# A change to a kernel

A Trainium2 kernel in raw Bass. Each change is traced through the code before it is run; then its result is given, and at the end why.

## The inputs

From the reference program:

~~~python
kernel_name = 'mk_adaln_ffn_d2_seqx_r4_4a1fcb'
~~~

The reference program's inputs, by name, type and shape:

~~~text
x: float32 [16, 256, 256]
itok_B_0_2: int32 [16]
itok_B_0_30: int32 [16]
L0_cond_W1: float32 [256, 64]
L0_cond_b1: float32 [64]
L0_cond_v: float32 [64]
L0_ffn_wg: float32 [32, 256]
L0_ffn_w1: float32 [32, 256, 256]
L0_ffn_w2: float32 [32, 256, 256]
L0_ffn_w3: float32 [32, 256, 256]
L0_ffn_sw1: float32 [256, 256]
L0_ffn_sw2: float32 [256, 256]
L0_ffn_sw3: float32 [256, 256]
L1_cond_W: float32 [32, 256, 256]
L1_cond_b: float32 [32, 256]
L1_ffn_ln1_g: float32 [256]
L1_ffn_ln1_b: float32 [256]
L1_ffn_Wqkv: float32 [256, 768]
L1_ffn_Wproj: float32 [256, 256]
L1_ffn_ln2_g: float32 [256]
L1_ffn_ln2_b: float32 [256]
L1_ffn_Wgate: float32 [256, 8]
L1_ffn_W1: float32 [8, 256, 1024]
L1_ffn_b1: float32 [8, 1024]
L1_ffn_W2: float32 [8, 1024, 256]
L1_ffn_b2: float32 [8, 256]
~~~

## The kernel

This version passes the check below. Parts that the changes do not touch are left out, as marked.

~~~python
from contextlib import ExitStack
import numpy as np
import concourse.bass as bass
from concourse import mybir
F32 = mybir.dt.float32
BF16 = mybir.dt.bfloat16
F32R = mybir.dt.float32r
I32 = mybir.dt.int32
U32 = mybir.dt.uint32
ALU = mybir.AluOpType
ACT = mybir.ActivationFunctionType
AX = mybir.AxisListType
P = 128
B, T, D = 16, 256, 256
N = B * T
NT = N // P
TB = T // P
DC = D // P
A0 = 64
E0, K0, G0, KG0 = 32, 4, 8, 4
CAP0 = int(1.25 * N * K0 / E0)
S0 = E0 * CAP0
# ... lines 23 to 26 left out
H, HD = 16, 16
HP = 32
HG = P // HP
NG = H // HG
EPS = 1e-5
NEG = -1e30
class Mark:
    def __init__(self, sem, value):
        self.sem, self.value = sem, value
class Queue:
    def __init__(self, new_sem, name):
        self.new_sem, self.name = new_sem, name
        self.steps, self.seen, self.last = [], {}, None
    def stage(self, what):
        self.sem, self.count = self.new_sem(f"{self.name}_{what}"), 0
    def wait(self, *marks):
        for m in marks:
            if m is not None and self.seen.get(id(m.sem), 0) < m.value:
                self.seen[id(m.sem)] = m.value
                self.steps.append(lambda e, m=m: e.wait_ge(m.sem, m.value))
    def run(self, fn, *marks):
        self.wait(*marks)
        self.steps.append(fn)
    def mark(self, fn, *marks):
        self.wait(*marks)
        self.count += 1
        self.last = Mark(self.sem, self.count)
        self.steps.append(lambda e, s=self.sem: fn(e).then_inc(s, 1))
        return self.last
    def chain(self, fn, *marks):
        return self.mark(fn, self.last, *marks)
    def play(self, engine):
        for step in self.steps:
            step(engine)
class Lane:
    def __init__(self, sem):
        self.sem, self.count = sem, 0
    def dma(self, queue, fn, *marks):
        queue.wait(*marks)
        self.count += 16
        queue.steps.append(lambda e: fn(e).then_inc(self.sem, 16))
        return Mark(self.sem, self.count)
def wide(ap, axis, shape):
    return ap.unsqueeze(axis).broadcast_to(shape)
def shape_constants():
    p = np.arange(P)
    ident = np.eye(P, dtype=np.float32)
    before = (p[:, None] < p[None, :]).astype(np.float32)
# ... lines 75 to 87 left out
    small = np.concatenate([
        np.tile(np.arange(G0), (P, 1)), np.tile(np.arange(E0), (P, 1)),
        np.tile(np.arange(E0) * CAP0 - S0, (P, 1)), np.tile(np.arange(E1) * CAP1 - S1, (P, 1)),
# ... lines 91 to 98 left out
def bass_adaln_ffn(nc, io, out, debug=None):
    ctx = ExitStack()
    with ctx:
        return _build(nc, ctx, io, out, debug)
def _build(nc, ctx, io, out, debug):
    def sem(name):
        return ctx.enter_context(nc.semaphore(name))
    def lanes(name, n):
        return [Lane(sem(f"{name}{i}")) for i in range(n)]
    def sb(name, shape, dt=F32, scope=ctx):
        return scope.enter_context(nc.sbuf_tensor(name, shape, dt))
    pe, act, dve, pool, sp = (Queue(sem, n) for n in ("pe", "act", "dve", "pool", "sp"))
    engines = [pe, act, dve, pool]
    def stage(name):
        for q in engines:
            q.stage(name)
    def meet(*queues):
        ends = [q.last for q in queues]
        for q in queues:
            q.wait(*ends)
    stage("pool0")
    PS = ctx.enter_context(nc.psum_tensor("banks", [P, 8, 512], F32))
    pooled = nc.dram_tensor("pooled", (N, D), F32, kind="Internal").ap()
    table0 = nc.dram_tensor("table0", (S0, 1), U32, kind="Internal").ap()
    done0 = nc.dram_tensor("done0", (S0 + 1, D), F32, kind="Internal").ap()
    normed = nc.dram_tensor("normed", (N + 1, D), F32, kind="Internal").ap()
    table1 = nc.dram_tensor("table1", (S1, 2), F32, kind="Internal").ap()
    X = sb("X", [P, NT, D])
    BIG = sb("BIG", [P, DC * N])
    XFT = BIG[:, :].rearrange("p (c n) -> p c n", c=DC)
    ident = sb("ident", [P, P])
    before = sb("before", [P, P])
# ... lines 131 to 154 left out
    def load_x(q, w):
        x_ready[q] = x_in[q].dma(sp, lambda e: e.dma_start(
            X[:, q * 8:q * 8 + w, :], x_v[:, q * 8:q * 8 + w, :]))
# ... lines 158 to 186 left out
    NXF = 4
    xf_out = lanes("xf_out", NXF)
    XF = sb("XF", [P, NXF, TB, D], scope=s)
# ... lines 190 to 224 left out
    M = {}
    def transposes(bank, src, waits):
        for c in range(DC):
            for t in range(TB):
                fn = lambda e, c=c, t=t: e.transpose(PS[:, bank, c * T + t * P:c * T + (t + 1) * P],
                                                     src(t)[:, c * P:(c + 1) * P], ident[:, :])
                if c == DC - 1 and t == TB - 1:
                    return pe.mark(fn, *waits)
                pe.run(fn, *waits)
    def bank2(bank, n=T):
        return PS[:, bank, :].rearrange("p (a n) -> p a n", n=n)
    def p_transpose(b):
        m = transposes(0, lambda t: X[:, TB * b + t, :], [c_base, x_ready[b // 4], M.get(("xT", b - 1))])
        M["xT", b] = act.mark(lambda e: e.activation(xT[:, b % 2, :, :], bank2(0), ACT.Copy), m, M.get(("hid", b - 2)))
    def p_hidden(b):
        for c in range(DC):
            fn = lambda e, c=c: e.matmul(PS[0:A0, 1, 0:T], w1c[:, c, :], xT[:, b % 2, c, :], start=(c == 0), stop=(c == DC - 1))
            if c < DC - 1:
                pe.run(fn, M["xT", b], M.get(("aT", b - 1)), c_cond)
        M["hid", b] = m = pe.mark(fn)
        M["aT", b] = act.mark(lambda e: e.activation(aT[:, b % 2, :], PS[0:A0, 1, 0:T], ACT.Tanh, bias=b1c[:, 0:1]),
                              m, c_cond, M.get(("sc", b - 2)))
    def p_mask(b):
        i = b % 2
        dve.mark(lambda e: e.scalar_tensor_tensor(mask[:, i, :, :], poolc[:, 1, :, :], kind[:, 0, b:b + 1],
                                                  poolc[:, 0, :, :], ALU.mult, ALU.add), M.get(("msc", b - 2)))
        M["mask", b] = dve.chain(lambda e: e.scalar_tensor_tensor(mask[:, i, :, :], poolc[:, 2, :, :], kind[:, 1, b:b + 1],
                                                                  mask[:, i, :, :], ALU.mult, ALU.add))
    def p_scores(b):
        i = b % 2
        M["sc", b] = m = pe.mark(lambda e: e.matmul(PS[:, 2, 0:T], vb[:, :], aT[:, i, :], start=True, stop=True),
                                 M["aT", b], m_vb, M.get(("msc", b - 1)))
        M["msc", b] = dve.mark(lambda e: e.tensor_tensor(msc[:, i, :, :], mask[:, i, :, :], wide(PS[:, 2, 0:T], 1, [P, TB, T]),
                                                         ALU.add), m, M["mask", b], M.get(("exp", b - 2)))
        m = dve.chain(lambda e: e.tensor_reduce(nmax[:, i, :], msc[:, i, :, :], AX.X, ALU.max, negate=True))
        for c in range(TB):
            m2 = act.mark(lambda e, c=c: e.activation(pr[:, i, c, :], msc[:, i, c, :], ACT.Exp, bias=nmax[:, i, c:c + 1],
                                                      accum_out=psum_[:, i, c:c + 1]), m, M.get(("prT_pe", b - 2)),
                          M.get(("pinv", b - 2)))
        M["exp", b] = m2
    def p_turn(b):
        i = b % 2
        m = None
        for lc in range(TB):
            for jc in range(TB):
                fn = lambda e, lc=lc, jc=jc: e.transpose(PS[:, 3, lc * T + jc * P:lc * T + (jc + 1) * P],
                                                         pr[:, i, jc, lc * P:(lc + 1) * P], ident[:, :])
                if lc == TB - 1 and jc == TB - 1:
                    m = pe.mark(fn)
                else:
                    pe.run(fn, M["exp", b], M.get(("prT", b - 1)))
        M["prT_pe", b] = m
# ... lines 277 to 279 left out
    def p_mix(b):
        i = b % 2
        for jc in range(TB):
            for lc in range(TB):
                fn = lambda e, jc=jc, lc=lc: e.matmul(PS[:, 4, jc * D:(jc + 1) * D], prT[:, i, lc, jc * P:(jc + 1) * P],
                                                      X[:, TB * b + lc, :], start=(lc == 0), stop=(lc == TB - 1))
                if jc == TB - 1 and lc == TB - 1:
                    M["mix", b] = m = pe.mark(fn)
                else:
                    pe.run(fn, M["prT", b], M.get(("XF", b - 1)))
        M["XF", b] = dve.mark(lambda e: e.tensor_tensor(XF[:, b % NXF, :, :], bank2(4), wide(pinv[:, i, :], 2, [P, TB, D]),
# ... lines 291 to 293 left out
    def p_turn_back(b):
        m = transposes(5, lambda t: XF[:, b % NXF, t, :], [M["XF", b], M.get(("XFT", b - 1))])
        M["XFT_pe", b] = m
        M["XFT", b] = act.mark(lambda e: e.activation(XFT[:, :, b * T:(b + 1) * T], bank2(5), ACT.Copy), m)
    R = 4
    class Router:
# ... lines 300 to 315 left out
        def choose(self, g, logits, m_logits):
            E, K, t0 = self.E, self.K, g * R
            S3 = [P, R, E]
            dve.chain(lambda e: e.tensor_reduce(self.nm[:, :], logits, AX.X, ALU.max, negate=True), m_logits)
            m = dve.chain(lambda e: e.tensor_tensor(self.sh[:, :, :], logits, wide(self.nm[:, :], 2, S3), ALU.add))
            m = act.mark(lambda e: e.activation(self.ex[:, :, :], self.sh[:, :, :], ACT.Exp), m)
            M["choose_free" + self.tag] = dve.last
            dve.wait(m)
            cand = self.ex
            if self.groups:
                G = self.groups
                dve.mark(lambda e: e.tensor_reduce(self.gs[:, :, :], self.ex[:, :, :].rearrange("p r (g k) -> p r g k", g=G),
                                                   AX.X, ALU.max))
                for r in range(R):
                    dve.chain(lambda e, r=r: e.max(self.gv[:, r, :], self.gs[:, r, :]))
                for r in range(R):
                    dve.chain(lambda e, r=r: e.max_index(self.gi[:, r, :], self.gv[:, r, :], self.gs[:, r, :]))
                dve.chain(lambda e: e.tensor_copy(self.gf[:, :, :], self.gi[:, :, :]))
                dve.chain(lambda e: e.tensor_tensor(self.ghit[:, :, :, :], wide(wide(iota[:, 0:G], 1, [P, R, G]), 2, [P, R, KG0, G]),
                                                    wide(self.gf[:, :, 0:KG0], 3, [P, R, KG0, G]), ALU.is_equal))
                dve.chain(lambda e: e.tensor_reduce(self.gk[:, :, :], self.ghit[:, :, :, :].rearrange("p r k g -> p r g k"),
                                                    AX.X, ALU.add))
                dve.chain(lambda e: e.tensor_scalar(self.gm[:, :, :], self.gk[:, :, :], -1.0, None, ALU.add))
                v4 = lambda a: a[:, :, :].rearrange("p r (g k) -> p r g k", g=G)
                SG = [P, R, G, E // G]
                dve.chain(lambda e: e.tensor_tensor(v4(self.cand), v4(self.ex), wide(self.gk[:, :, :], 3, SG), ALU.mult))
                dve.chain(lambda e: e.tensor_tensor(v4(self.cand), v4(self.cand), wide(self.gm[:, :, :], 3, SG), ALU.add))
                cand = self.cand
            for r in range(R):
                dve.chain(lambda e, r=r: e.max(self.tv[:, r, :], cand[:, r, :]))
            for r in range(R):
                dve.chain(lambda e, r=r: e.max_index(self.ti[:, r, :], self.tv[:, r, :], cand[:, r, :]))
            dve.chain(lambda e: e.tensor_copy(self.tf[:, :, :], self.ti[:, :, :]))
            S4 = [P, R, K, E]
            dve.chain(lambda e: e.tensor_tensor(self.hit[:, :, :, :], wide(wide(iota[:, 0:E], 1, S3), 2, S4),
                                                wide(self.tf[:, :, 0:K], 3, S4), ALU.is_equal))
            m_sel = dve.chain(lambda e: e.tensor_reduce(self.sel[:, :, :], self.hit[:, :, :, :].rearrange("p r k e -> p r e k"),
                                                        AX.X, ALU.add), M.get(("rank" + self.tag, g - 1)))
            m_cum = dve.chain(lambda e: e.tensor_copy(self.cum[:, 0, :], self.cum[:, R, :]))
            for r in range(R):
                m_cum = dve.chain(lambda e, r=r: e.tensor_tensor(self.cum[:, r + 1, :], self.cum[:, r, :], self.sel[:, r, :], ALU.add))
            M["sel" + self.tag, g] = m_cum
            dve.mark(lambda e: e.tensor_reduce(self.den[:, :], self.ex[:, :, :], AX.X, ALU.add))
            if self.groups:
                dve.mark(lambda e: e.tensor_reduce(self.top[:, :], self.tv[:, :, 0:K], AX.X, ALU.add))
                dve.chain(lambda e: e.scalar_tensor_tensor(self.den[:, :], self.den[:, :], 1e-9, self.top[:, :], ALU.mult, ALU.add))
            dve.chain(lambda e: e.reciprocal(self.den[:, :], self.den[:, :]))
            M["w" + self.tag, g] = dve.chain(lambda e: e.tensor_tensor(
                self.weights[:, t0:t0 + R, :], self.tv[:, :, 0:K], wide(self.den[:, :], 2, [P, R, K]), ALU.mult))
# ... lines 365 to 384 left out
    GB = R // TB
    scat0 = Lane(sem("scat0"))
    def p_logits(b):
        for t in range(TB):
            r = (TB * b + t) % R
            for c in range(DC):
# ... lines 391 to 393 left out
                if t == TB - 1 and c == DC - 1:
                    M["lg", b] = pe.mark(fn)
                else:
                    pe.run(fn, M["XFT", b], M.get("choose_free0"))
        if b % GB == GB - 1:
            router0.choose(b // GB, PS[:, 6, 0:R * E0].rearrange("p (r e) -> p r e", r=R), M["lg", b])
    def p_dispatch(b):
        if b % GB != GB - 1:
            return
        g = b // GB
        router0.rank(g, 7)
        for bb in range(b - GB + 1, b + 1):
            for t in range(TB):
                for k in range(K0):
                    M["scat0"] = scat0.dma(pool, lambda e, bb=bb, t=t, k=k: e.indirect_dma_start(
                        table0, bass.IndirectOffsetOnAxis(ap=slot0[:, TB * bb + t, k:k + 1], axis=0),
                        token[:, TB * bb + t:TB * bb + t + 1].bitcast(U32), None, bounds_check=S0 - 1, oob_is_err=False),
                        M["slot0", g], filled0, c_base)
# ... lines 412 to 429 left out
    NXE = 3
    CH = 512
    NCH = N // CH
# ... lines 433 to 442 left out
    def split(hi, lo, x, hi_marks, lo_marks=()):
        m_hi = act.mark(lambda e: e.activation(hi, x, ACT.Copy), *hi_marks)
        m_lo = dve.mark(lambda e: e.tensor_tensor(lo, x, hi.bitcast(F32), ALU.subtract), m_hi, *lo_marks)
        return m_hi, m_lo
    def product(o, a, b, start, stop, marked, *waits):
        for k, (i, j) in enumerate(((0, 0), (0, 1), (1, 0))):
            fn = lambda e, k=k, i=i, j=j: e.matmul(o, a[i], b[j], start=start and k == 0, stop=stop and k == 2,
                                                   skip_group_check=True)
            if marked and k == 2:
                return pe.mark(fn)
            pe.run(fn, *waits)
    parts = [(0, k) for k in range(NCH)] + [(n + 1, 0) for n in range(E0)]
    NPT = len(parts)
    W0, U, Dn = {}, {}, {}
    def load_w0(j):
        names = ("L0_ffn_sw1", "L0_ffn_sw3", "L0_ffn_sw2") if j == 0 else ("L0_ffn_w1", "L0_ffn_w3", "L0_ffn_w2")
        for i, name in enumerate(names):
            src = io[name] if j == 0 else io[name][j - 1]
            W0[j] = w_in[j % NW0].dma(sp, lambda e, i=i, src=src: e.dma_start(
                w0[:, j % NW0, i, :].rearrange("p (c f) -> p c f", c=DC), src.rearrange("(c p) f -> p c f", p=P)),
                *[M.get(("w_split", j - NW0, q)) for q in range(3)])
    def split_w(j, i):
        if j > E0:
            return
        flat = lambda t: t[:, j % 2, i, :, :].rearrange("p c f -> p (c f)")
        free = Dn.get(j - 2) if i == 2 else U.get(j - 2)
        _, M["w_split", j, i] = split(flat(hi_w), flat(lo_w), w0[:, j % NW0, i, :], [W0[j], free])
    for j in range(NW0):
# ... lines 471 to 473 left out
    XE, O = {}, {}
    def load_xe(n):
        for i in range(NS0):
            XE[n] = xe_in[n % NXE].dma(pool, lambda e, i=i: e.indirect_dma_start(
                xe[:, n % NXE, i, :], None, pooled, bass.IndirectOffsetOnAxis(ap=idx0[:, n, i:i + 1], axis=0)),
                m_idx0, *all_stored, M.get(("turned", n - NXE)))
    TURN, OUT = 4, 6
    t_free, o_free, free_h, hidden_free = [None] * 2, [None] * 2, [None] * 2, [None] * 2
    def tokens_x(k):
        i = k % 2
        for c in range(DC):
            _, M["x", k, c] = split(
                hi_x[:, i, c * CH:(c + 1) * CH], lo_x[:, i, c * CH:(c + 1) * CH], XFT[:, c, k * CH:(k + 1) * CH],
                [M.get(("up", k - 2))])
# ... lines 488 to 506 left out
    def up_unit(pt, hc, q, w):
        j, i = parts[pt][0], unit[0] % 2
        unit[0] += 1
        width = CH if j == 0 else CAP0
        for k in range(2):
            for c in range(DC):
# ... lines 513 to 522 left out
        def finish():
            dst = (slice(None), pt % 2, hc, slice(q * w, (q + 1) * w))
            _, M["h", pt, hc, q] = split(hi_h[dst], lo_h[dst], hidden[:, i, 0:w],
                                                            [m2, M.get(("down", pt - 2))])
            hidden_free[i] = M["h", pt, hc, q]
        flush()
        waiting.append(finish)
        M["up", pt] = U[j] = m
    def flush():
        while waiting:
            waiting.pop(0)()
    def down_pair(pt, u):
        j = parts[pt][0]
        n_tiles = (CH if j == 0 else CAP0) // P
        tiles = range(2 * u, min(2 * u + 2, n_tiles))
        if not tiles:
# ... lines 539 to 547 left out
        if j == 0:
            tt = parts[pt][1] * n_tiles + 2 * u
            o_free[u % 2] = dve.mark(lambda e: e.tensor_tensor(X[:, tt:tt + 2, :], X[:, tt:tt + 2, :], bank2(bank), ALU.add), m)
        else:
            n = j - 1
            o_free[u % 2] = M["res", n, u] = dve.mark(lambda e: e.tensor_copy(
                res[:, n % 2, 2 * u:2 * u + w, :], PS[:, bank, 0:w * D].rearrange("p (a n) -> p a n", n=D)), m, O.get(n - 2))
        M["down", pt] = Dn[j] = m
    def store_res(n):
        O[n] = res_out[n % 2].dma(sp, lambda e: e.dma_start(
            done0[n * CAP0:(n + 1) * CAP0, :].rearrange("(p s) d -> p s d", p=P), res[:, n % 2, :, :]),
            *[M["res", n, u] for u in range(3)])
    for i in range(3):
        split_w(0, i)
    load_w0(NW0)
    tokens_x(0)
    for n in range(2):
        load_xe(n)
    for pt in range(NPT + 1):
        if pt < NPT:
            j, k = parts[pt]
            if j:
                for h in range(4):
                    up_unit(pt, h // 2, h % 2, CAP0 // 2)
                    if h < 2:
                        split_w(j + 1, h)
                if j + 1 < E0:
                    load_xe(j + 1)
            else:
                for h in range(2):
                    up_unit(pt, h, 0, CH)
                    if k == NCH - 1:
                        split_w(1, h)
        flush_now = pt >= NPT - 1
        if flush_now:
            flush()
        nxt = pt + 1
        turning = nxt < NPT and parts[nxt][0] > 0
        if turning:
            turn_xe(parts[nxt][0] - 1, range(2))
        elif nxt < NPT:
            tokens_x(nxt)
        if pt > 0:
            down_pair(pt - 1, 0)
        if turning:
            turn_xe(parts[nxt][0] - 1, range(2, 3))
        if pt > 0:
            down_pair(pt - 1, 1)
            down_pair(pt - 1, 2)
            if parts[pt - 1][0]:
                store_res(parts[pt - 1][0] - 1)
        if pt < NPT and (j or k == NCH - 1):
            split_w(j + 1, 2)
            if j + 1 + NW0 <= E0:
                load_w0(j + 1 + NW0)
    all_done0 = [O[E0 - 2], O[E0 - 1]]
    layer0.close()
    stage("attn")
    meet(pe, act, dve, pool)
    region = ExitStack()
    ctx.enter_context(region)
    s = region
    ends = (pe.last, act.last, dve.last, pool.last)
    for q in (sp, pool, act, dve):
        q.wait(*ends, *all_done0)
    NGA = 2
    G0b = sb("G0b", [P, NGA, TB, K0, D], scope=s)
    WS = sb("WS", [P, 2, DC, D], scope=s)
    BS = sb("BS", [P, 2, D], scope=s)
    wqkv = sb("wqkv", [P, DC, 3 * D], scope=s)
    wproj = sb("wproj", [P, DC, D], scope=s)
    wgate = sb("wgate", [P, DC, E1], scope=s)
    lng = sb("lng", [P, 4, DC], scope=s)
    ropec = sb("ropec", [P, TB, 2, 2, HD // 2], scope=s)
    causal_f = sb("causal_f", [P, P], scope=s)
    causal = sb("causal", [P, HG, P], BF16, scope=s)
    ident_b = sb("ident_b", [P, P], BF16, scope=s)
    x1T = sb("x1T", [P, DC, T], scope=s)
    XC = sb("XC", [P, 3, TB, D], scope=s)
    st = sb("st", [P, 2, TB, 6], scope=s)
    mv = sb("mv", [P, 2, TB, 2], scope=s)
    ve = sb("ve", [P, 2, TB], scope=s)
    rs = sb("rs", [P, 2, TB], scope=s)
    xn = sb("xn", [P, TB, D], scope=s)
    hT1 = sb("hT1", [P, DC, T], scope=s)
    NP_ = 4
    QK = sb("QK", [P, TB, 2, H, NP_, HD], F32R, s)
    VP = sb("VP", [P, 2, TB, H, HP], scope=s)
    rm = sb("rm", [P, 2, 2, 2, H, HD], scope=s)
    HQ = P // (NP_ * HD)
    qT = sb("qT", [P, NG, HG // HQ, T], F32R, s)
    kT = sb("kT", [P, NG, HG // HQ, T], F32R, s)
    NPN = 2
    smax = sb("smax", [P, NPN, 2 * HG], scope=s)
    PN = sb("PN", [P, NPN, 3, 512], scope=s)
    PT = sb("PT", [P, NPN, 3, 512], scope=s)
    oT = sb("oT", [P, 2, NG, T], scope=s)
    rsum = sb("rsum", [P, TB, H], scope=s)
    at = sb("at", [P, TB, H, HD], scope=s)
    atT = sb("atT", [P, DC, T], scope=s)
    XR = sb("XR", [P, 2, TB, D], scope=s)
    NXN = 2
    XN2 = sb("XN2", [P, NXN, TB, D], scope=s)
    h2T = atT
    lgs = sb("lgs", [P, R * E1], scope=s)
    router1 = Router(region, "1", E1, K1, 0, CAP1, base1, w_pick1, slot1)
    gat0 = lanes("gat0_", NGA)
    ws_in = lanes("ws_in", 2)
    scat1 = Lane(sem("scat1"))
    xn_out = lanes("xn_out", NXN)
    base_out = Lane(sem("base_out"))
    attn_in = Lane(sem("attn_in"))
    out_v = out.rearrange("b (c p) d -> p (b c) d", p=P)
    for dst, src in ((causal_f[:, :], io["c_causal"]),
                     (wqkv[:, :, :], io["L1_ffn_WqkvT"].rearrange("(c p) f -> p c f", p=P)),
                     (wproj[:, :, :], io["L1_ffn_Wproj"].rearrange("(c p) f -> p c f", p=P)),
                     (wgate[:, :, :], io["L1_ffn_Wgate"].rearrange("(c p) f -> p c f", p=P)),
                     (lng[:, :, :], io["ln_cols"]), (ropec[:, :, :, :, :], io["c_rope"])):
        c_attn = attn_in.dma(sp, lambda e, d=dst, s_=src: e.dma_start(d, s_))
    W_all = io["L1_cond_W"].rearrange("c i o -> (c i) o")
    w1e_in = lanes("w1e_in", 2)
    W1E = {}
    def load_w1e(n, *marks):
        v = BIG[:, (n % 2) * N:(n % 2 + 1) * N]
        w1e_in[n % 2].dma(sp, lambda e: e.dma_start(v[:, 0:DC * F1].rearrange("p (c f) -> p c f", c=DC),
                                                    io["L1_ffn_W1"][n].rearrange("(c p) f -> p c f", p=P)), *marks)
        W1E[n] = w1e_in[n % 2].dma(sp, lambda e: e.dma_start(v[:, DC * F1:].rearrange("p (c f) -> p c f", f=D),
                                                             io["L1_ffn_W2"][n].rearrange("(c p) f -> p c f", p=P)))
    load_w1e(0)
    load_w1e(1)
    errands = []
    def run_errands(n):
        for _ in range(min(n, len(errands))):
            errands.pop(0)()
    def gather(b):
        def result(t, k):
            M["g0", b] = gat0[b % NGA].dma(pool, lambda e: e.indirect_dma_start(
                G0b[:, b % NGA, t, k, :], None, done0,
                bass.IndirectOffsetOnAxis(ap=slot0[:, TB * b + t, k:k + 1], axis=0)), M.get(("comb", b - NGA)), fill_end)
        def matrix(c):
            ws_in[b % 2].dma(pool, lambda e: e.indirect_dma_start(
                WS[:, b % 2, c, :], None, W_all, bass.IndirectOffsetOnAxis(ap=cat_row[:, b, c:c + 1], axis=0)),
                M.get(("xc_pe", b - 2)))
        def bias():
            M["ws", b] = ws_in[b % 2].dma(pool, lambda e: e.indirect_dma_start(
                BS[:, b % 2, :], None, io["L1_cond_b"], bass.IndirectOffsetOnAxis(ap=cat_id[:, b:b + 1], axis=0)),
                M.get(("xc", b - 2)))
        for t in range(TB):
            for k in range(K0):
                errands.append(lambda t=t, k=k: result(t, k))
        for c in range(DC):
            errands.append(lambda c=c: matrix(c))
        errands.append(bias)
    gather(0)
    run_errands(8)
    m_vp0 = pool.mark(lambda e: e.memset(VP[:, :, :, :, :], 0.0))
    m_vp0 = pool.mark(lambda e: e.memset(VP[:, :, :, :, HD:HD + 1], 1.0), m_vp0)
    run_errands(99)
    gather(1)
    run_errands(99)
    for j in range(HG):
        dve.mark(lambda e, j=j: e.tensor_copy(causal[:, j, :], causal_f[:, :]), c_attn)
    m_causal = dve.mark(lambda e: e.tensor_copy(ident_b[:, :], ident[:, :]))
    TBANK, OBANK, LBANK = 3, 5, 6
    light_free = [None, None]
    lcount = [0]
    def light():
        i = lcount[0] % 2
        lcount[0] += 1
        return i, LBANK + i, light_free[i]
    def combine(b, half=None):
        for t in range(TB) if half is None else (half,):
            tt = TB * b + t
            for k in range(K0):
                M["comb", b] = dve.chain(lambda e, t=t, k=k, tt=tt: e.scalar_tensor_tensor(
                    X[:, tt, :], G0b[:, b % NGA, t, k, :], w_pick0[:, tt, k:k + 1], X[:, tt, :], ALU.mult, ALU.add),
                    M["g0", b])
    def a_turn(b):
        i, bank, free = light()
        m = transposes(bank, lambda t: X[:, TB * b + t, :], [M["comb", b], free])
        light_free[i] = M["x1T", b] = act.mark(lambda e: e.activation(x1T[:, :, :], bank2(bank), ACT.Copy),
                                               m, M.get(("xc_pe", b - 1)))
    def tokens_by(bank, src, w, waits):
        for t in range(TB):
            for c in range(DC):
                fn = lambda e, t=t, c=c: e.matmul(PS[:, bank, t * D:(t + 1) * D], src[:, c, t * P:(t + 1) * P], w(c),
                                                  start=(c == 0), stop=(c == DC - 1))
                if t == TB - 1 and c == DC - 1:
                    return pe.mark(fn)
                pe.run(fn, *waits)
    pending = []
    def run_pending():
        while pending:
            pending.pop(0)()
    def norm(src, j, dst, dst_free, then):
        for t in range(TB):
            dve.mark(lambda e, t=t: e.bn_stats(st[:, j, t, :], src[:, t, :]), dve.last)
        for t in range(TB):
            dve.chain(lambda e, t=t: e.bn_aggr(mv[:, j, t, :], st[:, j, t, :]))
        m = dve.chain(lambda e: e.tensor_scalar(ve[:, j, :], mv[:, j, :, 1], EPS, None, ALU.add))
        m = pool.mark(lambda e: e.tensor_tensor(rs[:, j, :], ve[:, j, :], nhalf[:, :], ALU.pow), m, m_nhalf)
        def scale():
            for t in range(TB):
                m2 = dve.mark(lambda e, t=t: e.tensor_scalar(dst[:, t, :], src[:, t, :], mv[:, j, t, 0:1], rs[:, j, t:t + 1],
                                                             ALU.subtract, ALU.mult), m, *dst_free)
            then(m2)
        pending.append(scale)
    def a_matrix(b):
        i, bank, free = light()
        M["xc_pe", b] = m = tokens_by(bank, x1T, lambda c: WS[:, b % 2, c, :], [M["x1T", b], M["ws", b], free])
        light_free[i] = M["xc", b] = dve.mark(lambda e: e.tensor_tensor(
            XC[:, b % 3, :, :], bank2(bank), wide(BS[:, b % 2, :], 1, [P, TB, D]), ALU.add), m, M.get(("xr", b - 3)))
        norm(XC[:, b % 3, :, :], 0, xn, [M.get(("xn_pe", b - 1))], lambda m: M.update({("xn", b): m}))
    def affine_turn(src, waits, j, dst, dst_free):
        i, bank, free = light()
        m = transposes(bank, src, [*waits, free])
        for c in range(DC):
            light_free[i] = act.mark(lambda e, c=c: e.activation(
                dst[:, c, :], PS[:, bank, c * T:(c + 1) * T], ACT.Identity,
                bias=lng[:, j + 1, c:c + 1], scale=lng[:, j, c:c + 1]), m, dst_free, c_attn)
        return m, light_free[i]
    def a_norm_turn(b):
        M["xn_pe", b], M["hT1", b] = affine_turn(lambda t: xn[:, t, :], [M["xn", b]], 0, hT1, M.get(("v_pe", b - 1)))
    def a_qk(b, t):
        i, bank, free = light()
        for c in range(DC):
            fn = lambda e, c=c: e.matmul(PS[:, bank, :], hT1[:, c, t * P:(t + 1) * P], wqkv[:, c, 0:2 * D],
                                         start=(c == 0), stop=(c == DC - 1))
            if c < DC - 1:
                pe.run(fn, M["hT1", b], free, c_attn)
        m = pe.mark(fn)
        halves = "p q (h a f) -> p q (h a) f"
        src = PS[:, bank, :].rearrange("p (q h f) -> p q h f", q=2, f=HD // 2)
        for cs in range(2):
            m1 = dve.mark(lambda e, cs=cs: e.tensor_tensor(
                rm[:, t, cs, :, :, :].rearrange("p q h (a f) -> p q (h a) f", a=2), src,
                wide(ropec[:, t, cs, :, :], 2, [P, 2, 2 * H, HD // 2]), ALU.mult), m, M.get(("qk_split", b - 1, t)), c_attn)
        light_free[i] = m1
        h8 = HD // 2
        dst = rm[:, t, 0, :, :, :]
        pool.mark(lambda e: e.tensor_tensor(dst[:, :, :, 0:h8], rm[:, t, 0, :, :, 0:h8], rm[:, t, 1, :, :, h8:], ALU.subtract),
                  m1)
        M["qk", b, t] = pool.mark(lambda e: e.tensor_tensor(
            dst[:, :, :, h8:], rm[:, t, 1, :, :, 0:h8], rm[:, t, 0, :, :, h8:], ALU.add))
    def a_split_qk(b, t):
        for q in range(2):
            x = wide(rm[:, t, 0, q, :, :], 2, [P, H, 2, HD])
            hi, lo = ((QK[:, t, q, :, 0::2, :], QK[:, t, q, :, 1::2, :]) if q == 0 else
                      (QK[:, t, q, :, 0:2, :], QK[:, t, q, :, 2:4, :]))
            _, M["qk_split", b, t] = split(hi, lo, x, [M["qk", b, t], M.get(("qk_pe", b - 1))])
    def a_v(b):
        i, bank, free = light()
        M["v_pe", b] = m = tokens_by(bank, hT1, lambda c: wqkv[:, c, 2 * D:3 * D], [M["hT1", b], free])
        light_free[i] = M["vp", b] = act.mark(lambda e: e.activation(
            VP[:, b % 2, :, :, 0:HD], PS[:, bank, :].rearrange("p (t h f) -> p t h f", t=TB, h=H), ACT.Copy), m,
            m_vp0, M.get(("pv", b - 2)))
    def a_turn_heads(b, q, g):
        i, bank, free = light()
        for x in range(HG // HQ):
            for t in range(TB):
                h0 = g * HG + x * HQ
                fn = lambda e, x=x, t=t, h0=h0: e.transpose(
                    PS[:, bank, x * T + t * P:x * T + (t + 1) * P],
                    QK[:, t, q, h0:h0 + HQ, :, :].rearrange("p h s f -> p (h s f)").bitcast(F32), ident[:, :])
                if not (x == HG // HQ - 1 and t == TB - 1):
                    pe.run(fn, M["qk_split", b, 0], M["qk_split", b, 1], free)
        M["qk_pe", b] = m = pe.mark(fn)
        if q == 0:
            light_free[i] = M["qT", b, g] = act.mark(lambda e: e.activation(
                qT[:, g, :, :], bank2(bank), ACT.Copy), m, M.get(("scores", b - 1, g)))
        else:
            light_free[i] = M["kT", b, g] = dve.mark(lambda e: e.tensor_copy(
                kT[:, g, :, :], bank2(bank)), m, M.get(("scores", b - 1, g)))
    s_free = [None] * 3
    def open_masked(b, g, part, o, mask):
        pe.run(lambda e: e.matmul(o, ident_b[:, :], mask, start=True, stop=False, skip_group_check=True),
               s_free[part], m_causal, M["qT", b, g], M["kT", b, g])
    def scores(b, g):
        slot = g % NPN
        rows_ = P // HQ
        head = lambda t_, j, c0, c1: t_[(j % HQ) * rows_:(j % HQ + 1) * rows_, g, j // HQ, c0:c1]
        marks = [None] * 3
        for r in range(HQ):
            open_masked(b, g, r, PS[:, r, :].rearrange("p (x h k) -> p x h k", x=2, h=2)[:, :, 1, :], causal[:, 0:2, :])
            for x in range(2):
                fn = lambda e, x=x, r=r: e.matmul(PS[:, r, x * T:(x + 1) * T], head(qT, r + 2 * x, P, T), head(kT, r + 2 * x, 0, T),
                                                  start=False, stop=True, skip_group_check=True)
                if x == 0:
                    pe.run(fn)
            marks[r] = pe.mark(fn)
            if r == 0:
                open_masked(b, g, 2, PS[:, 2, :].rearrange("p (x k) -> p x k", x=HG), causal[:, :, :])
            pe.wait(marks[2])
            for j in (r, r + 2):
                fn = lambda e, j=j: e.matmul(PS[:, 2, j * P:(j + 1) * P], head(qT, j, 0, P), head(kT, j, 0, P),
                                             start=False, stop=True, skip_group_check=True)
                if j == r:
                    pe.run(fn)
            marks[2] = pe.mark(fn)
        for part in range(3):
            heads_, col = (2, 2 * part) if part < 2 else (HG, HG)
            M["smax", b, g, part] = dve.mark(lambda e, part=part, col=col, heads_=heads_: e.tensor_reduce(
                smax[:, slot, col:col + heads_], PS[:, part, :].rearrange("p (x k) -> p x k", x=heads_), AX.X, ALU.max, negate=True),
                marks[part], M.get(("exp", slot)))
        M["scores", b, g] = pe.last
    def exponentials(b, g, part):
        slot = g % NPN
        heads_, width, col = (2, T, 2 * part) if part < 2 else (HG, P, HG)
        for x in range(heads_):
            s_free[part] = act.mark(lambda e, x=x: e.activation(
                PN[:, slot, part, x * width:(x + 1) * width], PS[:, part, x * width:(x + 1) * width], ACT.Exp,
                bias=smax[:, slot, col + x:col + x + 1]), M["smax", b, g, part], M.get(("turned_p", slot)))
        M["exp", slot] = M["exp", b, g] = s_free[part]
    t_free1 = [None, None]
    tcount = [0]
    def turn_p(b, g, part):
        slot = g % NPN
        i = tcount[0] % 2
        tcount[0] += 1
        bank = TBANK + i
        if part < 2:
            srcs = []
            for x in range(2):
                j = part + 2 * x
                srcs += [PN[:, slot, 2, j * P:(j + 1) * P], PN[:, slot, part, x * T:x * T + P]]
        else:
            srcs = [PN[:, slot, j % 2, (j // 2) * T + P:(j // 2 + 1) * T] for j in range(HG)]
        for k, src in enumerate(srcs):
            fn = lambda e, k=k, src=src: e.transpose(PS[:, bank, k * P:(k + 1) * P], src, ident[:, :])
            if k < HG - 1:
                pe.run(fn, M["exp", b, g], t_free1[i])
        m = pe.mark(fn)
        if part < 2:
            t_free1[i] = act.mark(lambda e: e.activation(PT[:, slot, part, :], PS[:, bank, :], ACT.Copy), m, M.get(("pv", slot)))
        else:
            t_free1[i] = dve.mark(lambda e: e.tensor_copy(PT[:, slot, part, :], PS[:, bank, :]), m, M.get(("pv", slot)))
        M["PT", b, g, part] = t_free1[i]
        M["turned_p", slot] = m
    o_free1 = [None]
    def values(b, g):
        slot = g % NPN
        for j in range(HG):
            hh = g * HG + j
            rows_ = slice(HP * j, HP * (j + 1))
            pe.run(lambda e, hh=hh, j=j, rows_=rows_: e.matmul(
                PS[rows_, OBANK, 0:T], VP[:, b % 2, 0, hh, :], PT[:, slot, j % 2, (j // 2) * T:(j // 2 + 1) * T],
                start=True, stop=False, skip_group_check=True), *[M["PT", b, g, q] for q in range(3)], o_free1[0], M["vp", b])
            fn = lambda e, hh=hh, j=j, rows_=rows_: e.matmul(
                PS[rows_, OBANK, P:T], VP[:, b % 2, 1, hh, :], PT[:, slot, 2, j * P:(j + 1) * P],
                start=False, stop=True, skip_group_check=True)
            if j < HG - 1:
                pe.run(fn)
        M["pv", b] = M["pv", slot] = m = pe.mark(fn)
        o_free1[0] = M["oT", b] = act.mark(lambda e: e.activation(oT[:, b % 2, g, :], PS[:, OBANK, 0:T], ACT.Copy), m, M.get(("o_pe", b - 2)))
    def a_outputs(b, t):
        i, bank, free = light()
        for g in range(NG):
            fn = lambda e, g=g: e.transpose(PS[:, bank, g * P:(g + 1) * P], oT[:, b % 2, g, t * P:(t + 1) * P], ident[:, :])
            if g < NG - 1:
                pe.run(fn, M["oT", b], free)
        M["o_pe", b] = m = pe.mark(fn)
        v = PS[:, bank, :].rearrange("p (h f) -> p h f", h=H)
        dve.mark(lambda e: e.reciprocal(rsum[:, t, :], v[:, :, HD]), m)
        light_free[i] = M["at", b] = dve.chain(lambda e: e.tensor_tensor(
            at[:, t, :, :], v[:, :, 0:HD], wide(rsum[:, t, :], 2, [P, H, HD]), ALU.mult), M.get(("at_pe", b - 1)))
    def a_out_turn(b):
        i, bank, free = light()
        M["at_pe", b] = m = transposes(bank, lambda t: at[:, t, :, :].rearrange("p h f -> p (h f)"), [M["at", b], free])
        light_free[i] = M["atT", b] = act.mark(lambda e: e.activation(atT[:, :, :], bank2(bank), ACT.Copy), m, M.get(("proj", b - 1)), M.get(("lg1", b - 1)))
    def a_proj(b):
        i, bank, free = light()
        M["proj", b] = m = tokens_by(bank, atT, lambda c: wproj[:, c, :], [M["atT", b], free])
        j = b % 2
        light_free[i] = M["xr", b] = dve.mark(lambda e: e.tensor_tensor(XR[:, j, :, :], bank2(bank), XC[:, b % 3, :, :], ALU.add),
                                              m, M.get(("base", b - 2)))
        def store(m2):
            M["xn2", b] = m2
            M["xn_out", b] = xn_out[b % NXN].dma(sp, lambda e: e.dma_start(
                normed[b * T:(b + 1) * T, :].rearrange("(c p) d -> p c d", p=P), XN2[:, b % NXN, :, :]), m2)
        norm(XR[:, j, :, :], 1, XN2[:, b % NXN, :, :], [M.get(("xn_out", b - NXN)), M.get(("xn2_pe", b - NXN))], store)
        M["base", b] = pool.mark(lambda e: e.tensor_tensor(X[:, TB * b:TB * b + TB, :], X[:, TB * b:TB * b + TB, :], XR[:, j, :, :], ALU.add),
                                 M["xr", b])
        M["base_out"] = base_out.dma(sp, lambda e: e.dma_start(out_v[:, TB * b:TB * b + TB, :], X[:, TB * b:TB * b + TB, :]), M["base", b])
    def a_gate_turn(b):
        M["xn2_pe", b], M["h2T", b] = affine_turn(lambda t: XN2[:, b % NXN, t, :], [M["xn2", b]], 2, h2T, M.get(("lg1", b - 1)))
    def a_gate(b):
        i, bank, free = light()
        for t in range(TB):
            for c in range(DC):
                fn = lambda e, t=t, c=c: e.matmul(PS[:, bank, t * E1:(t + 1) * E1], h2T[:, c, t * P:(t + 1) * P], wgate[:, c, :],
                                                  start=(c == 0), stop=(c == DC - 1))
                if not (t == TB - 1 and c == DC - 1):
                    pe.run(fn, M["h2T", b], free)
        M["lg1", b] = pe.mark(fn)
        half = (b % GB) * TB * E1
        light_free[i] = dve.mark(lambda e: e.tensor_copy(lgs[:, half:half + TB * E1], PS[:, bank, 0:TB * E1]), M["lg1", b], dve.last)
        if b % GB == GB - 1:
            router1.choose(b // GB, lgs[:, :].rearrange("p (r e) -> p r e", r=R), dve.last)
    def a_dispatch(b):
        if b % GB != GB - 1:
            return
        g = b // GB
        i, bank, free = light()
        pe.wait(free)
        router1.rank(g, bank)
        light_free[i] = M["slot1", g]
        def entry(tt, k):
            M["scat1"] = scat1.dma(pool, lambda e: e.indirect_dma_start(
                table1, bass.IndirectOffsetOnAxis(ap=slot1[:, tt, k:k + 1], axis=0),
                pair1[:, tt, k, :], None, bounds_check=S1 - 1, oob_is_err=False), M["slot1", g], M["w1", g], m_pair, filled1)
        for tt in range(g * R, (g + 1) * R):
            for k in range(K1):
                errands.append(lambda tt=tt, k=k: entry(tt, k))
    def light_stages(b, g, gap):
        run_pending()
        for f, off in PLAN[g, gap]:
            if 0 <= b + off < B and not (b < 0 and f is gather):
                f(b + off)
        run_errands(2)
    turn = lambda q, g: lambda b: a_turn_heads(b, q, g)
    PLAN = {
        (0, 0): [(a_turn, 1), (turn(0, 1), 0)], (0, 1): [(a_gate, -2)],
        (0, 2): [(a_matrix, 1), (turn(1, 1), 0)], (0, 3): [(a_dispatch, -2)],
        (1, 0): [(a_norm_turn, 1), (turn(0, 2), 0)], (1, 1): [(lambda b: a_qk(b, 0), 1)],
        (1, 2): [(lambda b: a_qk(b, 1), 1), (turn(1, 2), 0)],
        (1, 3): [(lambda b: combine(b, 0) if b > 1 else None, 2), (lambda b: a_outputs(b, 0), -1), (lambda b: a_outputs(b, 1), -1)],
        (2, 0): [(a_out_turn, -1), (turn(0, 3), 0)], (2, 1): [(a_v, 1), (turn(1, 3), 0)],
        (2, 2): [(a_proj, -1), (lambda b: a_split_qk(b, 0), 1)],
        (2, 3): [(lambda b: combine(b, 1) if b > 1 else None, 2), (lambda b: a_split_qk(b, 1), 1)],
        (3, 0): [], (3, 1): [(a_gate_turn, -1)],
        (3, 2): [(turn(0, 0), 1), (gather, 3)], (3, 3): [(turn(1, 0), 1)],
    }
    combine(0)
    combine(1)
    gather(2)
    for g in range(NG):
        for gap in range(4):
            light_stages(-1, g, gap)
    for b in range(B + 2):
        for g in range(NG):
            b1, g1 = (b, g - 1) if g >= 1 else (b - 1, g - 1 + NG)
            b2, g2 = (b, g - 2) if g >= 2 else (b - 1, g - 2 + NG)
            if b < B:
                scores(b, g)
            light_stages(b, g, 0)
            if b < B:
                exponentials(b, g, 0)
            if 0 <= b1 < B:
                turn_p(b1, g1, 0)
                turn_p(b1, g1, 1)
            if b < B:
                exponentials(b, g, 1)
            light_stages(b, g, 1)
            if 0 <= b1 < B:
                turn_p(b1, g1, 2)
            if b < B:
                exponentials(b, g, 2)
            light_stages(b, g, 2)
            if 0 <= b2 < B:
                values(b2, g2)
            light_stages(b, g, 3)
    run_errands(99)
    region.close()
    stage("experts1")
    meet(pe, act, dve, pool)
    region = ExitStack()
    ctx.enter_context(region)
    s = region
    ends = (pe.last, act.last, dve.last, pool.last)
    all_normed = [M["xn_out", b] for b in range(B - NXN, B)]
    for q in (sp, pool, act, dve):
        q.wait(*ends, *all_normed, M["base_out"])
    HS = 512
    NH = CAP1 // HS
    NS1 = HS // P
    FC = F1 // P
    tab = sb("tab", [P, E1, CAP1 // P, 2], scope=s)
    xe1 = X[:, 0:3 * NS1, :].rearrange("p (u i) d -> p u i d", u=3)
    res1 = X[:, 3 * NS1:6 * NS1, :].rearrange("p (u i) d -> p u i d", u=3)
    hi_w1, lo_w1 = (sb(n, [P, 2, 2 * DC * F1], F32R, s) for n in ("hi_w1", "lo_w1"))
    hi_x1, lo_x1 = (sb(n, [P, 2, DC, HS], F32R, s) for n in ("hi_x1", "lo_x1"))
    hi_h1, lo_h1 = (sb(n, [P, FC, HS], F32R, s) for n in ("hi_h1", "lo_h1"))
    x1 = sb("x1", [P, 2, HS], scope=s)
    NHF = 3
    hidden1 = sb("hidden1", [P, NHF, HS], scope=s)
    b1s = sb("b1s", [P, E1, FC], scope=s)
    b2s = sb("b2s", [P, 2, D], scope=s)
    lng1 = sb("lng1", [P, 4, DC], scope=s)
    xe1_in = lanes("xe1_in", 3)
    b2_in = lanes("b2_in", 2)
    res1_out = lanes("res1_out", 3)
    tab_in = Lane(sem("tab_in")).dma(sp, lambda e: e.dma_start(
        tab[:, :, :, :], table1.rearrange("(e p i) w -> p e i w", e=E1, p=P)), M["scat1"])
    e1_in = Lane(sem("e1_in"))
    e1_in.dma(sp, lambda e: e.dma_start(b1s[:, :, :], io["b1_cols"]))
    c_e1 = e1_in.dma(sp, lambda e: e.dma_start(lng1[:, :, :], io["ln_cols"]))
    units = [(n, h) for n in range(E1) for h in range(NH)]
    X1, B2, O1 = {}, {}, {}
    def who(n, h, i):
        return tab[:, n, h * NS1 + i, 0:1].bitcast(U32)
    def load1(u):
        n, h = units[u]
        for i in range(NS1):
            X1[u] = xe1_in[u % 3].dma(pool, lambda e, i=i: e.indirect_dma_start(
                xe1[:, u % 3, i, :], None, normed, bass.IndirectOffsetOnAxis(ap=who(n, h, i), axis=0)),
                tab_in, M.get(("t1", u - 3)), fill_end)
        if h == 0:
            B2[n] = b2_in[n % 2].dma(sp, lambda e: e.dma_start(b2s[:, n % 2, :], io["L1_ffn_b2"][n].partition_broadcast(P)),
                                     M.get(("r1", u - NH - 1)))
    NWQ = 8
    WQ = 2 * DC * F1 // NWQ
    def split_w1(n, k):
        if n >= E1:
            return
        cols = slice(k * WQ, (k + 1) * WQ)
        free = M.get(("u1", NH * (n - 1) - 1)) if k < NWQ // 2 else M.get(("d1", NH * (n - 1) - 1))
        _, M["w1_split", n] = split(hi_w1[:, n % 2, cols], lo_w1[:, n % 2, cols],
                                    BIG[:, (n % 2) * N + k * WQ:(n % 2) * N + (k + 1) * WQ], [W1E[n], free])
    tb_free, x1_free = [None, None], [None, None]
    def turn1(u):
        for c in range(DC):
            for i in range(NS1):
                fn = lambda e, c=c, i=i: e.transpose(PS[:, c, i * P:(i + 1) * P], xe1[:, u % 3, i, c * P:(c + 1) * P], ident[:, :])
                if i < NS1 - 1:
                    pe.run(fn, X1[u], tb_free[c])
            m = pe.mark(fn)
            tb_free[c] = dve.mark(lambda e, c=c: e.tensor_scalar(
                x1[:, c, :], PS[:, c, :], lng1[:, 2, c:c + 1], lng1[:, 3, c:c + 1], ALU.mult, ALU.add),
                m, c_e1, x1_free[c])
            _, M["x1eT", u, c] = split(hi_x1[:, u % 2, c, :], lo_x1[:, u % 2, c, :], x1[:, c, :],
                                       [tb_free[c], M.get(("u1", u - 2))])
            x1_free[c] = M["x1eT", u, c]
        M["t1", u] = m
    ub_free, hf_free = [None] * 3, [None] * NHF
    ub = [0]
    waiting1 = []
    def up1(u):
        n, h = units[u]
        for f in range(FC):
            k, hs = ub[0] % 3, ub[0] % NHF
            ub[0] += 1
            for c in range(DC):
                col = c * F1 + f * P
                m = product(PS[:, 2 + k, :], [t[:, n % 2, col:col + P] for t in (hi_w1, lo_w1)],
                            [t[:, u % 2, c, :] for t in (hi_x1, lo_x1)], c == 0, c == DC - 1, c == DC - 1,
                            M["w1_split", n], M["x1eT", u, 0], M["x1eT", u, 1], ub_free[k])
            ub_free[k] = mh = act.mark(lambda e, f=f, k=k, hs=hs: e.activation(
                hidden1[:, hs, :], PS[:, 2 + k, :], ACT.Gelu, bias=b1s[:, n, f:f + 1]), m, c_e1, hf_free[hs])
            def finish(f=f, hs=hs, mh=mh):
                _, M["h1", u, f] = split(hi_h1[:, f, :], lo_h1[:, f, :], hidden1[:, hs, :], [mh, M.get(("d1", u - 1))])
                hf_free[hs] = M["h1", u, f]
            if waiting1:
                waiting1.pop()()
            waiting1.append(finish)
            if f % 2:
                split_w1(n + 1, h * NWQ // 2 + f // 2)
        waiting1.pop()()
        M["u1", u] = m
    db_free = [None, None]
    def down1(u):
        n, h = units[u]
        for f in range(FC):
            for i in range(NS1):
                col = DC * F1 + f * D
                last = f == FC - 1 and i % 2 == 1
                m = product(PS[:, 5 + i // 2, (i % 2) * D:(i % 2 + 1) * D], [t[:, f, i * P:(i + 1) * P] for t in (hi_h1, lo_h1)],
                            [t[:, n % 2, col:col + D] for t in (hi_w1, lo_w1)], f == 0 and i % 2 == 0, last, last,
                            M["h1", u, f], db_free[i // 2])
                if last:
                    done(u, i // 2, m)
        M["d1", u] = m
    def done(u, q, m):
        n, h = units[u]
        db_free[q] = M["r1", u] = dve.mark(lambda e: e.tensor_tensor(
            res1[:, u % 3, 2 * q:2 * q + 2, :], bank2(5 + q), wide(b2s[:, n % 2, :], 1, [P, 2, D]), ALU.add),
            m, B2[n], O1.get(u - 3))
        for i in range(2 * q, 2 * q + 2):
            mg = dve.mark(lambda e, i=i: e.tensor_scalar(res1[:, u % 3, i, :], res1[:, u % 3, i, :],
                                                         tab[:, n, h * NS1 + i, 1:2], None, ALU.mult), M["r1", u])
            O1[u] = res1_out[u % 3].dma(pool, lambda e, i=i: e.indirect_dma_start(
                out_rows, bass.IndirectOffsetOnAxis(ap=who(n, h, i), axis=0), res1[:, u % 3, i, :], None,
                bounds_check=N - 1, oob_is_err=False, compute_op=ALU.add),
                mg, M["base_out"], *[O1.get(v) for v in range(u - 2 - h, u - h)])
    out_rows = out.rearrange("b t d -> (b t) d")
    load1(0)
    load1(1)
    for k in range(NWQ):
        split_w1(0, k)
    turn1(0)
    for u in range(len(units)):
        n, h = units[u]
        up1(u)
        if u + 1 < len(units):
            turn1(u + 1)
        if u + 2 < len(units):
            load1(u + 2)
        down1(u)
        if h == NH - 1 and n + 2 < E1:
            load_w1e(n + 2, M["w1_split", n])
    sp.wait(*[O1[u] for u in range(len(units) - 3, len(units))], M["base_out"], fill_end, filled0, filled1,
            *all_done0, *all_stored, *all_normed, M["scat0"], M["scat1"])
    region.close()
    block = ctx.enter_context(nc.Block())
    @block.sync
    def _(e):
        sp.play(e)
    @block.gpsimd
    def _(e):
        pool.play(e)
    @block.tensor
    def _(e):
        pe.play(e)
    @block.scalar
    def _(e):
        act.play(e)
    @block.vector
    def _(e):
        dve.play(e)
# ... lines 1166 to 1179 left out
def kernel(**inputs):
    import concourse.bacc as _bacc
    from concourse.bass_utils import run_bass_kernel_spmd as _run
    nc = _bacc.Bacc("TRN2", target_bir_lowering=False, num_devices=1)
    arrays = lay_out(inputs)
    io = {k: nc.dram_tensor(f"in_{k}", v.shape, mybir.dt.from_np(v.dtype), kind="ExternalInput").ap() for k, v in arrays.items()}
    out = nc.dram_tensor("out_0", (B, T, D), F32, kind="ExternalOutput").ap()
    bass_adaln_ffn(nc, io, out)
    r = _run(nc, [{f"in_{k}": v for k, v in arrays.items()}], core_ids=[0])
    return r.results[0]["out_0"]
~~~

## The check

Each version is built for the chip and then run in the instruction-level simulator with its race detector on. The run must end, and the outputs must be finite and agree with the reference within bounds. A version can fail by a data race, a semaphore race, a deadlock, NaN or inf, wrong values, a read of memory that it has not written, or a refusal by the build. The simulator fills memory that was never written with NaN and refuses most reads of bytes that still belong to an earlier tile. The race detector takes semaphore waits and drains, with what follows from them, as order. Queue order serves between TensorE's matmuls and transposes, except in the row-tile case below; on another engine it does not order a compute instruction's write after an earlier compute instruction's read, whatever the distance. It also counts as data races, when nothing orders them, two engines on one PSUM bank and 32-partition quadrant, reads included; two matmuls from different row tiles of one tiling mode into one bank and quadrant; and two Pool instructions in which different Q7 cores both read or both write the same 16 partitions, the cores being counted from each operand's start partition. A wait on an engine's compute instruction covers its earlier compute instructions. Most reads of SBUF or PSUM bytes last written under another tensor's name are refused, padding included.

## Change 1, to the kernel above

~~~diff
--- before.py
+++ after.py
@@ -735,10 +735,11 @@
                 if t == TB - 1 and c == DC - 1:
                     return pe.mark(fn)
                 pe.run(fn, *waits)
-    pending = []
+    pending = [[], []]
     def run_pending():
-        while pending:
-            pending.pop(0)()
+        pending.append([])
+        for f in pending.pop(0):
+            f()
     def norm(src, j, dst, dst_free, then):
         for t in range(TB):
             dve.mark(lambda e, t=t: e.bn_stats(st[:, j, t, :], src[:, t, :]), dve.last)
@@ -751,7 +752,7 @@
                 m2 = dve.mark(lambda e, t=t: e.tensor_scalar(dst[:, t, :], src[:, t, :], mv[:, j, t, 0:1], rs[:, j, t:t + 1],
                                                              ALU.subtract, ALU.mult), m, *dst_free)
             then(m2)
-        pending.append(scale)
+        pending[-1].append(scale)
     def a_matrix(b):
         i, bank, free = light()
         M["xc_pe", b] = m = tokens_by(bank, x1T, lambda c: WS[:, b % 2, c, :], [M["x1T", b], M["ws", b], free])
@@ -941,6 +942,7 @@
         M["lg1", b] = pe.mark(fn)
         half = (b % GB) * TB * E1
         light_free[i] = dve.mark(lambda e: e.tensor_copy(lgs[:, half:half + TB * E1], PS[:, bank, 0:TB * E1]), M["lg1", b], dve.last)
+    def a_choose(b):
         if b % GB == GB - 1:
             router1.choose(b // GB, lgs[:, :].rearrange("p (r e) -> p r e", r=R), dve.last)
     def a_dispatch(b):
@@ -965,17 +967,24 @@
                 f(b + off)
         run_errands(2)
     turn = lambda q, g: lambda b: a_turn_heads(b, q, g)
+    turn = lambda q, g: lambda b: a_turn_heads(b, q, g)
     PLAN = {
-        (0, 0): [(a_turn, 1), (turn(0, 1), 0)], (0, 1): [(a_gate, -2)],
-        (0, 2): [(a_matrix, 1), (turn(1, 1), 0)], (0, 3): [(a_dispatch, -2)],
-        (1, 0): [(a_norm_turn, 1), (turn(0, 2), 0)], (1, 1): [(lambda b: a_qk(b, 0), 1)],
-        (1, 2): [(lambda b: a_qk(b, 1), 1), (turn(1, 2), 0)],
-        (1, 3): [(lambda b: combine(b, 0) if b > 1 else None, 2), (lambda b: a_outputs(b, 0), -1), (lambda b: a_outputs(b, 1), -1)],
-        (2, 0): [(a_out_turn, -1), (turn(0, 3), 0)], (2, 1): [(a_v, 1), (turn(1, 3), 0)],
-        (2, 2): [(a_proj, -1), (lambda b: a_split_qk(b, 0), 1)],
-        (2, 3): [(lambda b: combine(b, 1) if b > 1 else None, 2), (lambda b: a_split_qk(b, 1), 1)],
-        (3, 0): [], (3, 1): [(a_gate_turn, -1)],
-        (3, 2): [(turn(0, 0), 1), (gather, 3)], (3, 3): [(turn(1, 0), 1)],
+        (0, 0): [(a_turn, 1), (turn(0, 1), 0)],
+        (0, 1): [(a_gate_turn, -2)],
+        (0, 2): [(a_matrix, 1), (turn(1, 1), 0)],
+        (0, 3): [(a_gate, -2)],
+        (1, 0): [(turn(0, 2), 0), (lambda b: combine(b, 0) if b > 1 else None, 2)],
+        (1, 1): [(a_norm_turn, 1)],
+        (1, 2): [(turn(1, 2), 0), (a_choose, -2)],
+        (1, 3): [(lambda b: a_qk(b, 0), 1)],
+        (2, 0): [(lambda b: a_outputs(b, 0), -1), (lambda b: a_outputs(b, 1), -1), (lambda b: combine(b, 1) if b > 1 else None, 2)],
+        (2, 1): [(turn(0, 3), 0), (lambda b: a_qk(b, 1), 1)],
+        (2, 2): [(turn(1, 3), 0), (a_out_turn, -1)],
+        (2, 3): [(a_dispatch, -2), (a_v, 1)],
+        (3, 0): [(lambda b: a_split_qk(b, 0), 1), (lambda b: a_split_qk(b, 1), 1), (a_proj, -1)],
+        (3, 1): [],
+        (3, 2): [(turn(0, 0), 1), (gather, 3)],
+        (3, 3): [(turn(1, 0), 1)],
     }
     combine(0)
     combine(1)
~~~

### Trace

1. The diff in order.
 - `pending` becomes a list of lists. `run_pending` appends an empty list and runs the popped front one, and `norm` appends `scale` to `pending[-1]`. Buffers: xn, XN2, XC, XR, mv, rs.
 - `a_gate` loses its `router1.choose`, which moves to `a_choose` (lgs, router tiles, DVE and ACT).
 - `turn` is defined twice.
 - `PLAN` moves `a_gate_turn` to the next iteration, (0,1) with offset -2. `a_gate` goes to (0,3), `a_choose` to (1,2), `a_dispatch` to (2,3), the combines to (1,0) and (2,0), `a_norm_turn` to (1,1), and `a_qk` to (1,3) and (2,1). `a_outputs` goes to (2,0), `a_out_turn` to (2,2), `a_v` to (2,3), both splits and `a_proj` to (3,0), and the turns for g=3 to (2,1) and (2,2). Banks 6 and 7 are touched through `light()`.

2. Delay of `scale`. The list starts as [A,B], and a norm appends to the last list. The next `run_pending` makes [A,B,C] and runs A; the one after runs B. `scale` is therefore emitted two gaps after its norm. `a_matrix` at (0,2) gives `M["xn", b]` at the start of (1,0), and `a_norm_turn` reads it at (1,1). `a_proj` at (3,0) gives `M["xn2", b]` at (3,2), and `a_gate_turn` reads it at the next (0,1). In the prologue (b=-1), xn(0) is set at (1,0) and read at (1,1). The last norm is `a_proj(15)` at b=16, (3,0). It runs at (3,2), so `M["xn_out", 15]` exists before `all_normed`.

3. Do the longer-lived operands of `scale` get overwritten? `mv[:, j]` and `rs[:, j]` are next written by the same j one iteration later. `bn_stats` waits on `dve.last` and the rest is chained, and pool's `pow` waits on that chain. XC has three slots, and `a_matrix(b)` waits on `xr(b-3)`, a DVE mark after that scale. XR has two slots. `a_proj(b)` writes XR after a PE matmul that needed `atT(b)`, hence a DVE `at` mark later in the queue than scale(b-2). That wait covers the earlier read. `dst_free` is taken at norm time: `xn_pe(b-1)` dates from (1,1) of the iteration before. `xn2_pe(b-2)` was set at (0,1) of the iteration in which `a_outputs(b-1)` runs, well before `a_proj(b)`. Both exist.

4. `h2T = atT` puts two users on one tile. In iteration i, `a_gate_turn(i-2)` writes at (0,1) and `a_gate(i-2)` reads at (0,3). `a_out_turn(i-1)` writes at (2,2), `a_proj(i-1)` reads at (3,0), and the next (0,1) writes again. The write at (2,2) waits on `M.get(("lg1", b - 1))`, set at (0,3). The write at (0,1) waits on its transposes' mark m, which follows the proj matmuls on PE, where MATMULs complete in program order. The alternation is preserved.

5. lgs and choose. `a_gate` copies half 0 at even b and half 1 at odd b, at (0,3). `a_choose` runs at (1,2) of the odd one with `dve.last`, which is later than the copy. The next overwrite is at (0,3) of the following iteration and waits on `dve.last`, covering both DVE reads of lgs. `a_dispatch` at (2,3) comes after choose, so `M["sel1", g]` and `M["w1", g]` exist. The body of `rank` is left out; its inputs are not rewritten until choose(g+1), two iterations on. At b=17 block 15 is gated, chosen and dispatched, and `run_errands(99)` empties the list.

6. Q, K and V. hT1 is written at (1,1) after `v_pe(b-1)`, then read at (1,3), (2,1) and (2,3); the V read is the last on PE. rm[t] is rewritten after `qk_split(b-1, t)` from the previous (3,0). QK is overwritten at (3,0) with `qk_pe(b-1)`. The last turn of that block is now turn(1,3) at (2,2), before (3,0), so the mark is the final one. turn(0,0) at (3,2) follows both splits. `scores(b,3)` is traced before (3,0), after (2,1) and (2,2) set its qT and kT. Groups 1 and 2 have theirs by (0,2) and (1,2).

7. VP and oT. `a_v(i+1)` at (2,3) waits on `pv(i-1)`. values(i-1,3) was traced in g=1, so the mark is final. For b=2 the key ("pv",0) is also the slot key and holds values(1,0), already queued and later than block 0's, so it is safe. For b=3 the key ("pv",1) holds values(1,3), the last of block 1. `a_outputs(i-1)` at (2,0) reads oT after values(i-1,3), and values(i,0) writes the other slot. rsum is rewritten after a PE mark depending on `smax(b,3)`, later in DVE than the preceding `at` read. `at` waits on `at_pe(b-1)`, set at (2,2) of the iteration before.

8. Errands against the earlier combine. `combine(b, 0)` looks up `M["g0", b]` while tracing, so all eight gathers must be emitted by then, otherwise it would wait on a partial lane count. Without dispatch, gather(3) is queued at b=0, (3,2), and two per gap brings eight by b=1, (0,1). Combine(3,0) is at (1,0), so that holds. In odd iterations from b=3, `a_dispatch` queues R*K1 = 4*K1 entries at (2,3). Gaps (2,3), (3,0) and (3,1) run 6, and (3,2), (3,3) and (0,0) to (0,3) run 12, making 18. The need is 4*K1+8, so K1 up to 2 holds: for K1=2, 16 of 18. The line defining K1 is left out. F1=1024 and CAP1=1024 follow from BIG's 4096-column halves and the eight weight chunks over h, but K1 does not; K1=4 would need 24 and would leave `combine` reading ungathered rows. Nothing printed establishes K1=4.

9. The gather's own waits. gather(i+3) results wait on `comb(i+1)`, finished in iteration i-1. Its matrix errand waits on `xc_pe(i+1)`, set at (0,2) of iteration i. For gather(2) the matrix errand runs at b=-1, (1,0), after `a_matrix(0)` at (0,2). Its bias runs at (1,1) with `xc(0)`. `a_matrix(b)` needs `M["ws", b]`, emitted at latest around (1,0) one iteration earlier.

10. Banks 6 and 7. Each moved function that uses them takes `light()` and its `free` at trace time and stores a new one before the next call. `a_choose` takes none, since its logits are in SBUF. `a_dispatch` still does `pe.wait(free)`. Every bank reuse therefore waits on its last reader, in the new order too.

11. Could a cycle arise? Every Mark is created after its instruction is queued, and the scale closures use marks already queued. Waits only point backwards in trace order, so none closes. The second `turn` is identical. No tile is added and no operand changes its engine or memory.

12. Weighing: no fault follows from the printed lines. The riskiest access is `combine(b, 0)` at (1,0), closed by `run_errands(2)` over nine gaps when K1 is 2; the hidden K1 is the remaining doubt. Next is the atT/h2T tile, closed by `M.get(("lg1", b - 1))`. The forecast is a pass.

Verdict before the run: it passes the check (chance of passing: 87 in 100).

### Result

The version passed the check.

## Why change 1 passed

A near version failed with a semaphore race:

~~~text
SemaphoreRace: DVE (I-19373) waits for semaphore $136 gat0_1 >= 192, which can be met by Pool (I-1540) (incremented it to 144), Pool (I-1543) (incremented it to 160), Pool (I-1546) (incremented it to 176), Pool (I-1549) (incremented it to 192) and also by Pool (I-1552) (incremented it to 208), Pool (I-1555) (incremented it to 224), Pool (I-1558) (incremented it to 240), Pool (I-1561) (incremented it to 256): on hardware the wait may pass after either.
~~~

From that version to this one:

~~~diff
--- before.py
+++ after.py
@@ -970,13 +970,13 @@
     turn = lambda q, g: lambda b: a_turn_heads(b, q, g)
     PLAN = {
-        (0, 0): [(lambda b: combine(b, 0) if b > 1 else None, 2), (a_turn, 1), (turn(0, 1), 0)],
+        (0, 0): [(a_turn, 1), (turn(0, 1), 0)],
         (0, 1): [(a_gate_turn, -2)],
         (0, 2): [(a_matrix, 1), (turn(1, 1), 0)],
         (0, 3): [(a_gate, -2)],
-        (1, 0): [(a_choose, -2), (turn(0, 2), 0)],
+        (1, 0): [(turn(0, 2), 0), (lambda b: combine(b, 0) if b > 1 else None, 2)],
         (1, 1): [(a_norm_turn, 1)],
-        (1, 2): [(turn(1, 2), 0)],
+        (1, 2): [(turn(1, 2), 0), (a_choose, -2)],
         (1, 3): [(lambda b: a_qk(b, 0), 1)],
-        (2, 0): [(lambda b: combine(b, 1) if b > 1 else None, 2), (lambda b: a_outputs(b, 0), -1), (lambda b: a_outputs(b, 1), -1)],
+        (2, 0): [(lambda b: a_outputs(b, 0), -1), (lambda b: a_outputs(b, 1), -1), (lambda b: combine(b, 1) if b > 1 else None, 2)],
         (2, 1): [(turn(0, 3), 0), (lambda b: a_qk(b, 1), 1)],
         (2, 2): [(turn(1, 3), 0), (a_out_turn, -1)],
~~~

`combine(b, 0)` was the easiest thing to break. It waits on `M["g0", b]`, and that entry holds only the last gather emitted so far in trace order.

`gather(3)` is queued at (3,2) of b=0, and each gap ends with `run_errands(2)`. Lane `gat0_1` already stands at 128 from block 1. The near version called `combine(b, 0)` in (0,0) of b=1, when only (3,2) and (3,3) had run. Four gathers of 16 make 128+64=192, the value in the message. The other four, to 256, come later in Pool's program without waiting for that combine or for the first four, so any mix of DMA completions can meet 192. The message gives ids rather than blocks, but the counts fix block 3: `gat0_1` serves the odd blocks at 128 each, so 144 to 256 are the eight gathers of block 3.

In this version the call stands in `(1, 0): [(turn(0, 2), 0), (lambda b: combine(b, 0) if b > 1 else None, 2)]`. All eight gathers are out by (0,1), so the wait is for 256, the lane's full count so far.

The rule, from the message and the DMA page of the Trainium skill, is that only the full increment says the data landed. Later blocks also carry dispatch entries: with K1 up to 2, at most 16 of 18 errand places are needed. K1 is not printed. The other moves keep their waits, `M.get(("lg1", b - 1))` on `atT` among them.

The trace in hindsight. The forecast was right. Step 8 decided it: gathers emitted by the time `combine` looks up `M["g0", b]`. Recounted, gaps (3,2), (3,3), (0,0) and (0,1) give eight gathers before (1,0). After a dispatch, 6+12=18 places stand against 4*K1+8. The pass settles the doubt in step 8 in the simulator: no `combine` waited on a partial count, which fits K1 of at most 2 though K1 stays unprinted. Steps 5 and 8 rested on left-out lines, the body of `rank` and the definition of K1. How the chip behaves is not run.

To carry over. When a consumer moves to an earlier gap of a trace-time schedule with an errand queue, count the errands emitted before its mark is looked up, including the backlog after a dispatch: a mark taken midway asks for a partial DMA count that later gathers can also meet.
